# A change to a kernel

A Trainium2 kernel in Tile for eight cores. Each change is traced through the code before it is run; then its result is given, and at the end why.

## The inputs

From the reference program:

~~~python
kernel_name = 'mk_adaln_ffn_d2_seqx_r8_968af3'
~~~

The reference program's inputs, by name, type and shape, before any split over the cores:

~~~text
x: bfloat16 [32, 128, 128]
cond_512: bfloat16 [32, 64]
L0_cond_weight: bfloat16 [128, 128]
L0_cond_bias: bfloat16 [128]
L0_cond_affine_w: bfloat16 [128, 64]
L0_cond_affine_b: bfloat16 [128]
L0_ffn_Wg: bfloat16 [128, 8]
L0_ffn_W1: bfloat16 [8, 128, 176]
L0_ffn_W2: bfloat16 [8, 128, 176]
L0_ffn_W3: bfloat16 [8, 176, 128]
L0_ffn_Ws1: bfloat16 [128, 352]
L0_ffn_Ws2: bfloat16 [128, 352]
L0_ffn_Ws3: bfloat16 [352, 128]
L1_cond_down_project: bfloat16 [128, 32]
L1_cond_down_gamma: bfloat16 [64, 32]
L1_cond_down_beta: bfloat16 [64, 32]
L1_cond_up_project: bfloat16 [32, 128]
L1_cond_up_gamma: bfloat16 [64, 128]
L1_cond_up_beta: bfloat16 [64, 128]
L1_ffn_ln1_g: bfloat16 [128]
L1_ffn_ln1_b: bfloat16 [128]
L1_ffn_w_qkv: bfloat16 [128, 384]
L1_ffn_b_qkv: bfloat16 [384]
L1_ffn_w_o: bfloat16 [128, 128]
L1_ffn_b_o: bfloat16 [128]
L1_ffn_ln2_g: bfloat16 [128]
L1_ffn_ln2_b: bfloat16 [128]
L1_ffn_gate_w: bfloat16 [128, 8]
L1_ffn_gate_b: bfloat16 [8]
L1_ffn_W1: bfloat16 [8, 128, 512]
L1_ffn_b1: bfloat16 [8, 512]
L1_ffn_W2: bfloat16 [8, 512, 128]
L1_ffn_b2: bfloat16 [8, 128]
~~~

## The kernel

This version passes the check below.

~~~python
import functools
import numpy as np
import ml_dtypes
from contextlib import ExitStack
from concourse import bass, mybir
from concourse.libnrt import (TRN2_NUM_CORES_PER_NODE, PhysicalAddress, get_dma_mask_from_physical,
                              logical_to_physical_core_id)
F32 = mybir.dt.float32
BF16 = mybir.dt.bfloat16
ALU = mybir.AluOpType
ACT = mybir.ActivationFunctionType
AX = mybir.AxisListType
ALL = ("core_a", "core_b", "hbm")
def input_shard_spec():
    return {"x": (ALL, None, None), "cond_512": (ALL, None)}
def _const_table():
    p = np.arange(128)
    ident = np.eye(128, dtype=np.float32)
    fold = np.eye(128, dtype=np.float32)
    fold[127, :] = -1.0
    ejc = np.stack([np.where(p % 32 == 8 * j, -1.0, 0.0) for j in range(4)], axis=1)
    mask = np.stack([((p % 32) // 8 == j).astype(np.float32) for j in range(4)], axis=1)
    sel = np.zeros((128, 128), np.float32)
    for e in range(8):
        sel[e, 16 * e:16 * e + 16] = 1.0 / 16.0
    unit = np.zeros((128, 128), np.float32)
    unit[0, 127] = 1.0
    return (ident.astype(ml_dtypes.bfloat16),
            np.concatenate([fold, ejc, mask, sel, unit], axis=1).astype(ml_dtypes.bfloat16))
@functools.cache
def _phys(node_id_4):
    return [logical_to_physical_core_id(lg, node_id_4, trn_type="TRN2") for lg in range(TRN2_NUM_CORES_PER_NODE)]
def send_to_first(tc, cc, sem, every, mine):
    for arm in tc.SwitchCoreId([mybir.EngineType.Pool]):
        rank = arm.logical % 8
        phys = _phys(arm.node_id_4)
        first = (arm.logical - rank) % TRN2_NUM_CORES_PER_NODE
        dst = phys[first]
        pa = PhysicalAddress.from_phys(dst)
        cc.remote_dma(every[:, rank, :], mine, remote_sem=sem, pid=pa.pnc, routing_id=pa.rid,
                      dma_engine_mask=get_dma_mask_from_physical(phys[first + rank], dst))
        if rank == 0:
            total = sum(get_dma_mask_from_physical(phys[first + r], dst).bit_count() for r in range(8))
            cc.wait_inc(sem, total, acquire=[every])
def drain(*gens):
    for g in gens:
        for _ in g:
            pass
def weave(a, b, na=1, nb=1):
    live = [a, b]
    while live:
        for g, n in ((a, na), (b, nb)):
            if g in live:
                for _ in range(n):
                    if next(g, StopIteration) is StopIteration:
                        live.remove(g)
                        break
def kernel(tc, ins, outs):
    nc = tc.nc
    V, S, G, T, Y = nc.vector, nc.scalar, nc.gpsimd, nc.tensor, nc.sync
    out = outs[0]
    itab, ctab = [nc.inline_tensor(a, name=n) for a, n in zip(_const_table(), ("itab", "ctab"))]
    with ExitStack() as es:
        P1 = es.enter_context(tc.tile_pool(name="persist", bufs=1))
        W = es.enter_context(tc.tile_pool(name="work", bufs=2))
        H3 = es.enter_context(tc.tile_pool(name="hid", bufs=4))
        PA = es.enter_context(tc.tile_pool(name="psab", bufs=2, space=bass.MemoryType.PSUM))
        PM = es.enter_context(tc.tile_pool(name="psm", bufs=3, space=bass.MemoryType.PSUM))
        PS = es.enter_context(tc.tile_pool(name="pst", bufs=2, space=bass.MemoryType.PSUM))
        PC = es.enter_context(tc.tile_pool(name="psacc", bufs=1, space=bass.MemoryType.PSUM))
        def pt(name, shape, dt=BF16):
            return P1.tile(shape, dt, name=name)
        def wt(name, shape, dt=BF16):
            return W.tile(shape, dt, name=name, tag=name)
        def psa(shape=(128, 2, 256)):
            return PA.tile(list(shape), F32, name="ab", tag="ab")
        def psm(shape, dt=F32):
            return PM.tile(shape, dt, name="m", tag="m")
        def pss(shape, dt=F32):
            return PS.tile(shape, dt, name="t", tag="t")
        def row(name):
            return ins[name].rearrange("(o c) -> o c", o=1)
        def col(name):
            return ins[name].rearrange("(c o) -> c o", o=1)
        accs = PC.tile([128, 2, 256], F32, name="accs")
        identt = pt("identt", [128, 128])
        consts = pt("consts", [128, 392])
        cond = pt("cond", [4, 64])
        aw = pt("aw", [128, 64])
        wc = pt("wc", [128, 128])
        xtok = pt("xtok", [128, 4, 128])
        cA = pt("cA", [128, 2])
        cB = pt("cB", [128, 8])
        wg = pt("wg", [128, 8])
        ws1 = pt("ws1", [128, 384])
        ws2 = pt("ws2", [128, 384])
        ws3 = pt("ws3", [128, 3, 128])
        w1a = pt("w1a", [128, 8, 176])
        w2a = pt("w2a", [128, 8, 176])
        w3 = pt("w3", [128, 11, 128])
        dp = pt("dp", [128, 32])
        up = pt("up", [32, 128])
        gb = pt("gb", [64, 320])
        wqkv = pt("wqkv", [128, 384])
        wo = pt("wo", [128, 128])
        bo_row = pt("bo_row", [1, 128])
        gw = pt("gw", [128, 8])
        grow = pt("grow", [1, 8])
        m1 = pt("m1", [128, 8, 512])
        m2 = pt("m2", [128, 32, 128])
        b1r = pt("b1r", [1, 4096])
        b2 = pt("b2", [8, 128])
        Y.dma_start(out=cond[:], in_=ins["cond_512"][:, :])
        S.dma_start(out=aw[:], in_=ins["L0_cond_affine_w"][:, :])
        Y.dma_start(out=identt[:], in_=itab[:, :])
        S.dma_start(out=wc[:], in_=ins["L0_cond_weight"][:, :])
        G.dma_start(out=cA[:, 0:1], in_=col("L0_cond_affine_b"))
        G.dma_start(out=cA[:, 1:2], in_=col("L0_cond_bias"))
        xv = ins["x"].rearrange("s l c -> l s c")
        for h in range(2):
            Y.dma_start(out=xtok[:, 2 * h:2 * h + 2, :], in_=xv[:, 2 * h:2 * h + 2, :])
        Y.dma_start(out=ws1[:, 0:352], in_=ins["L0_ffn_Ws1"][:, :])
        Y.dma_start(out=ws2[:, 0:352], in_=ins["L0_ffn_Ws2"][:, :])
        for h in range(2):
            for w, n in ((w1a, "L0_ffn_W1"), (w2a, "L0_ffn_W2")):
                Y.dma_start(out=w[:, 4 * h:4 * h + 4, :], in_=ins[n][4 * h:4 * h + 4].rearrange("e c h -> c e h"))
        G.dma_start(out=wg[:], in_=ins["L0_ffn_Wg"][:, :])
        G.dma_start(out=gb[:, 0:32], in_=ins["L1_cond_down_gamma"][:, :])
        G.dma_start(out=gb[:, 32:64], in_=ins["L1_cond_down_beta"][:, :])
        G.dma_start(out=gb[:, 64:192], in_=ins["L1_cond_up_gamma"][:, :])
        Y.dma_start(out=ws3[:, 0:2, :], in_=ins["L0_ffn_Ws3"][0:256, :].rearrange("(c p) k -> p c k", p=128))
        Y.dma_start(out=ws3[0:96, 2, :], in_=ins["L0_ffn_Ws3"][256:352, :])
        Y.dma_start(out=w3[:], in_=ins["L0_ffn_W3"].rearrange("e h k -> (e h) k").rearrange("(p c) k -> p c k", c=11))
        Y.dma_start(out=consts[:], in_=ctab[:, :])
        Y.dma_start(out=wqkv[:], in_=ins["L1_ffn_w_qkv"][:, :])
        Y.dma_start(out=wo[:], in_=ins["L1_ffn_w_o"][:, :])
        ident = identt[:]
        fold = consts[:, 0:128]
        ejc = consts[:, 128:132]
        sel8 = consts[0:8, 136:264]
        unit = consts[0:1, 264:392]
        zeros = pt("zeros", [128, 128])
        V.memset(zeros[:], 0.0)
        warm = pt("warm", [128, 2], F32)
        S.activation(warm[:], zeros[:, 0:2], ACT.Silu)
        nhalf = pt("nhalf", [128, 4], F32)
        V.memset(nhalf[:], -0.5)
        ones1 = pt("ones1", [1, 128])
        V.memset(ones1[:], 1.0)
        V.memset(ws1[:, 352:384], 0.0)
        V.memset(ws2[:, 352:384], 0.0)
        V.memset(ws3[96:128, 2, :], 0.0)
        with tc.high_priority(offset=-3000):
            for _ in range(60):
                T.matmul(accs[:, 0, 0:128], zeros[:], zeros[:], start=True, stop=True)
        tr_ps = psm([128, 2, 128], BF16)
        T.transpose(tr_ps[0:64, 1, 0:4], cond[:], ident[0:4, 0:4])
        T.transpose(tr_ps[0:64, 0, :], aw[:], ident)
        wc_ps = psm([128, 128], BF16)
        T.transpose(wc_ps[:], wc[:], ident)
        awT = pt("awT", [64, 128])
        condT = pt("condT", [64, 4])
        wT = pt("wT", [128, 128])
        wT2 = pt("wT2", [128, 128], F32)
        V.tensor_copy(condT[:], tr_ps[0:64, 1, 0:4])
        V.tensor_copy(awT[:], tr_ps[0:64, 0, :])
        S.activation(wT2[:], wc_ps[:], ACT.Square)
        cAf = pt("cAf", [128, 2], F32)
        V.tensor_copy(cAf[:], cA[:])
        st_ps = pss([128, 8])
        T.matmul(st_ps[:, 0:4], awT[:], condT[:], start=True, stop=True)
        sT = pt("sT", [128, 4], F32)
        V.tensor_scalar(sT[:], st_ps[:, 0:4], 0.125, cAf[:, 0:1], ALU.mult, ALU.add)
        s2 = pt("s2", [128, 4], F32)
        V.tensor_tensor(s2[:], sT[:], sT[:], ALU.mult)
        V.tensor_copy(wT[:], wc_ps[:])
        d_ps = pss([128, 8])
        T.matmul(d_ps[:, 0:4], wT2[:], s2[:], start=True, stop=True)
        dd = pt("dd", [128, 4], F32)
        V.tensor_scalar(dd[:], d_ps[:, 0:4], 1e-8, None, ALU.add)
        dco = pt("dco", [128, 4], F32)
        G.tensor_tensor(dco[:], dd[:], nhalf[:], ALU.pow)
        G.dma_start(out=gb[:, 192:320], in_=ins["L1_cond_up_beta"][:, :])
        G.dma_start(out=dp[:], in_=ins["L1_cond_down_project"][:, :])
        G.dma_start(out=up[:], in_=ins["L1_cond_up_project"][:, :])
        for i, n in enumerate(["L1_ffn_ln1_g", "L1_ffn_ln1_b", "L1_ffn_ln2_g", "L1_ffn_ln2_b"]):
            G.dma_start(out=cB[:, i:i + 1], in_=col(n))
        G.dma_start(out=cB[:, 4:7], in_=ins["L1_ffn_b_qkv"].rearrange("(k c) -> c k", k=3))
        G.dma_start(out=bo_row[:], in_=row("L1_ffn_b_o"))
        G.dma_start(out=gw[:], in_=ins["L1_ffn_gate_w"][:, :])
        G.dma_start(out=grow[:], in_=row("L1_ffn_gate_b"))
        Y.dma_start(out=m1[:], in_=ins["L1_ffn_W1"].rearrange("e c h -> c e h"))
        Y.dma_start(out=b1r[:], in_=ins["L1_ffn_b1"].rearrange("e f -> (e f)").rearrange("(o f) -> o f", o=1))
        Y.dma_start(out=b2[:], in_=ins["L1_ffn_b2"][:, :])
        for h in range(2):
            Y.dma_start(out=m2[:, 16 * h:16 * h + 16, :],
                        in_=ins["L1_ffn_W2"][4 * h:4 * h + 4].rearrange("e f k -> (e f) k").rearrange("(c p) k -> p c k", p=128))
        weff = pt("weff", [128, 4, 128])
        for b in range(4):
            V.tensor_scalar(weff[:, b, :], wT[:], sT[:, b:b + 1], None, ALU.mult)
        xT = pt("xT", [128, 512])
        yf = pt("yf", [128, 512], F32)
        yT = pt("yT", [128, 512])
        for h in range(2):
            hs = slice(h * 256, h * 256 + 256)
            x_ps = psm([128, 256], BF16)
            for t in range(2):
                T.transpose(x_ps[:, t * 128:(t + 1) * 128], xtok[:, 2 * h + t, :], ident)
            S.copy(xT[:, hs], x_ps[:])
        for h in range(2):
            hs = slice(h * 256, h * 256 + 256)
            y_ps = psm([128, 256])
            for t in range(2):
                b = 2 * h + t
                sl = slice(b * 128, (b + 1) * 128)
                T.matmul(y_ps[:, t * 128:(t + 1) * 128], weff[:, b, :], xT[:, sl], start=True, stop=True)
            for t in range(2):
                b = 2 * h + t
                sl = slice(b * 128, (b + 1) * 128)
                if t == 0:
                    V.tensor_scalar(yf[:, sl], y_ps[:, 0:128], dco[:, b:b + 1], cAf[:, 1:2], ALU.mult, ALU.add)
                else:
                    S.activation(yf[:, sl], y_ps[:, 128:256], ACT.Identity, bias=cAf[:, 1:2], scale=dco[:, b:b + 1])
            V.tensor_scalar(yT[:, hs], yf[:, hs], 256.0, -256.0, ALU.min, ALU.max)
        w1p = pt("w1p", [128, 11, 128])
        w2p = pt("w2p", [128, 11, 128])
        def permute(h):
            for eng, dst, src in ((S.copy, w1p, w1a), (V.tensor_copy, w2p, w2a)):
                eng(dst[:, :, 64 * h:64 * h + 64],
                    src[:].rearrange("q e h -> q (e h)").rearrange("q (p c) -> q c p", c=11)[:, :, 64 * h:64 * h + 64])
        wd = pt("wd", [128, 4, 32])
        wu = pt("wu", [32, 4, 128])
        bor = pt("bor", [1, 128])
        zb = pt("zb", [128, 128])
        m1p = pt("m1p", [128, 8, 512])
        cBf = pt("cBf", [128, 8], F32)
        maskf = pt("maskf", [128, 4], F32)
        foldg = pt("foldg", [128, 128])
        g1c, b1c, g2c, b2c, bqc, bkc, bvc = [cBf[:, i:i + 1] for i in range(7)]
        def cond1():
            G.tensor_copy(cBf[:, 0:7], cB[:, 0:7])
            G.tensor_copy(maskf[:], consts[:, 132:136])
            dn_ps = pss([128, 4, 64])
            for b in range(4):
                T.matmul(dn_ps[:, b, :], condT[:, b:b + 1].broadcast_to([64, 128]), gb[:, 0:64], start=True, stop=True)
            dn = pt("dn", [128, 4, 64], F32)
            S.copy(dn[:], dn_ps[:])
            wdt = pt("wdt", [128, 4, 32], F32)
            G.tensor_tensor(wdt[:], dn[:, :, 0:32], dp[:].unsqueeze(1).broadcast_to([128, 4, 32]), ALU.mult)
            G.tensor_tensor(wd[:], wdt[:], dn[:, :, 32:64], ALU.add)
            yield
            us = pt("us", [32, 4, 256], F32)
            wut = pt("wut", [32, 4, 128], F32)
            for q in range(2):
                up_ps = psm([32, 2, 256])
                for i in range(2):
                    b = 2 * q + i
                    T.matmul(up_ps[:, i, :], condT[:, b:b + 1].broadcast_to([64, 32]), gb[:, 64:320], start=True, stop=True)
                bs = slice(2 * q, 2 * q + 2)
                S.copy(us[:, bs, :], up_ps[:])
                G.tensor_tensor(wut[:, bs, :], us[:, bs, 0:128], up[:].unsqueeze(1).broadcast_to([32, 2, 128]), ALU.mult)
                G.tensor_tensor(wu[:, bs, :], wut[:, bs, :], us[:, bs, 128:256], ALU.add)
                yield
            bo_ps = pss([1, 128])
            T.matmul(bo_ps[:], cB[:, 6:7], wo[:], start=True, stop=True)
            V.tensor_tensor(bor[:], bo_ps[:], bo_row[:], ALU.add)
            yield
        def fold1():
            G.tensor_scalar(foldg[:], fold, g2c, None, ALU.mult)
            G.tensor_copy(foldg[:, 127:128], cB[:, 3:4])
            for e in range(8):
                f_ps = psa((128, 512))
                T.matmul(f_ps[:], foldg[:], m1[:, e, :], start=True, stop=False)
                T.matmul(f_ps[:], unit, b1r[:, 512 * e:512 * e + 512], start=False, stop=True)
                S.copy(m1p[:, e, :], f_ps[:])
                yield
            z_ps = pss([128, 128])
            T.matmul(z_ps[:], sel8, b2[:], start=True, stop=True)
            S.copy(zb[:], z_ps[:])
            yield
        vaugs, mexps, nts = [], [], []
        for h in range(2):
            va = pt(f"vaug{h}", [128, 2, 16, 9])
            G.memset(va[:, :, :, 8:9], 1.0)
            me = pt(f"mexp{h}", [128, 2, 128])
            G.memset(me[:], 0.0)
            n2 = pt(f"n2{h}", [128, 2, 128])
            n2p = pt(f"n2p{h}", [128, 2, 128])
            G.memset(n2p[:], 1.0)
            vaugs.append(va)
            mexps.append(me)
            nts.append((n2, n2p))
        def gates(src, wmat, brow, box):
            lg_ps = pss([128, 2, 8])
            for t in range(2):
                T.matmul(lg_ps[:, t, :], src[:, t * 128:(t + 1) * 128], wmat, start=True, stop=brow is None)
                if brow is not None:
                    T.matmul(lg_ps[:, t, :], ones1[:], brow, start=False, stop=True)
            lg = wt("lg", [128, 2, 8], F32)
            V.tensor_copy(lg[:], lg_ps[:])
            mx = wt("mx", [128, 2, 8], F32)
            for t in range(2):
                V.max(mx[:, t, :], lg[:, t, :])
            df = wt("df", [128, 2], F32)
            V.tensor_tensor(df[:], mx[:, :, 0], mx[:, :, 1], ALU.subtract)
            th = wt("th", [128, 2], F32)
            S.activation(th[:], df[:], ACT.Tanh, scale=0.5)
            yield
            ga = wt("ga", [128, 2, 8], F32)
            gc = wt("gc", [128, 2, 8], F32)
            V.tensor_tensor(ga[:], lg[:], mx[:, :, 1:2].broadcast_to([128, 2, 8]), ALU.is_ge)
            V.tensor_tensor(gc[:], lg[:], mx[:, :, 0:1].broadcast_to([128, 2, 8]), ALU.is_ge)
            wl = wt("wl", [128, 2], F32)
            V.tensor_scalar(wl[:], th[:], -0.5, 0.5, ALU.mult, ALU.add)
            V.tensor_tensor(gc[:], gc[:], th[:].unsqueeze(2).broadcast_to([128, 2, 8]), ALU.mult)
            V.tensor_tensor(ga[:], ga[:], wl[:].unsqueeze(2).broadcast_to([128, 2, 8]), ALU.mult)
            ge = wt("ge", [128, 2, 128])
            V.tensor_tensor(ge[:].rearrange("p t (e r) -> p t e r", r=16),
                            ga[:].unsqueeze(3).broadcast_to([128, 2, 8, 16]),
                            gc[:].unsqueeze(3).broadcast_to([128, 2, 8, 16]), ALU.add)
            g_ps = pss([128, 256], BF16)
            for t in range(2):
                T.transpose(g_ps[:, t * 128:(t + 1) * 128], ge[:, t, :], ident)
            gt = wt("G", [128, 256])
            V.tensor_copy(gt[:], g_ps[:])
            box.append(gt)
            yield
        PAIRS = [(11, 12), (13, 0), (1, 2), (3, 4), (5, 6), (7, 8), (9, 10)]
        def ffn0(h, gbox, box):
            ts = slice(h * 256, (h + 1) * 256)
            y = yT[:, ts]
            acc = accs[:, h, :]
            def wts(c):
                if c < 11:
                    return w1p[:, c, :], w2p[:, c, :], w3[:, c, :]
                q = c - 11
                return ws1[:, 128 * q:128 * q + 128], ws2[:, 128 * q:128 * q + 128], ws3[:, q, :]
            def down(pair, hd):
                for i, c in enumerate(pair):
                    T.matmul(acc, wts(c)[2], hd[:, i, :], start=(c == 11 and h == 0), stop=(c == 10),
                             skip_group_check=True)
            late = None
            for k, pair in enumerate(PAIRS):
                pa = psa()
                pb = psm([128, 2, 256])
                for i, c in enumerate(pair):
                    T.matmul(pa[:, i, :], wts(c)[0], y, start=True, stop=True)
                for i, c in enumerate(pair):
                    T.matmul(pb[:, i, :], wts(c)[1], y, start=True, stop=True)
                sa = H3.tile([128, 2, 256], BF16, name="sa", tag="sa")
                hd = H3.tile([128, 2, 256], BF16, name="hd", tag="hd")
                S.activation(sa[:], pa[:], ACT.Silu)
                V.tensor_tensor(hd[:], sa[:], pb[:], ALU.mult)
                if late:
                    down(*late)
                i0 = 0 if pair[0] < 11 else 1
                if pair[1] < 11:
                    g0 = gbox[0]
                    V.tensor_tensor(hd[:, i0:2, :], hd[:, i0:2, :],
                                    g0[:].unsqueeze(1).broadcast_to([128, 2 - i0, 256]), ALU.mult)
                late = (pair, hd)
                yield
            down(*late)
            x1 = wt("x1", [128, 256])
            V.tensor_tensor(x1[:], acc, xT[:, ts], ALU.add)
            box.append(x1)
            yield
        def stats(src, nm):
            st = wt(nm + "st", [128, 2, 6], F32)
            mv = wt(nm + "mv", [128, 2, 2], F32)
            for t in range(2):
                V.bn_stats(st[:, t, :], src[:, t, :])
            for t in range(2):
                V.bn_aggr(mv[:, t, :], st[:, t, :])
            ve = wt(nm + "ve", [128, 2], F32)
            V.tensor_scalar(ve[:], mv[:, :, 1], 1e-5, None, ALU.add)
            rs = wt(nm + "rs", [128, 2], F32)
            G.tensor_tensor(rs[:], ve[:], nhalf[:, 0:2], ALU.pow)
            return mv, rs
        def attn_pre(h, x1, box):
            va, me = vaugs[h], mexps[h]
            dn = pss([32, 256])
            for t in range(2):
                T.matmul(dn[:, t * 128:(t + 1) * 128], wd[:, 2 * h + t, :], x1[:, t * 128:(t + 1) * 128], start=True, stop=True)
            act = wt("act", [32, 256])
            S.activation(act[:], dn[:], ACT.Relu)
            yield
            x2p = pss([128, 2, 128])
            for t in range(2):
                T.matmul(x2p[:, t, :], x1[:, t * 128:(t + 1) * 128], ident, start=True, stop=False)
                T.matmul(x2p[:, t, :], act[:, t * 128:(t + 1) * 128], wu[:, 2 * h + t, :], start=False, stop=True)
            x2 = wt("x2", [128, 2, 128], F32)
            S.copy(x2[:], x2p[:])
            mv, rs = stats(x2p, "l1")
            yield
            n = wt("n1", [128, 2, 128])
            for t in range(2):
                V.tensor_scalar(n[:, t, :], x2[:, t, :], mv[:, t, 0:1], rs[:, t:t + 1], ALU.subtract, ALU.mult)
            n_ps = pss([128, 256], BF16)
            for t in range(2):
                T.transpose(n_ps[:, t * 128:(t + 1) * 128], n[:, t, :], ident)
            hT = wt("hT", [128, 256])
            V.tensor_scalar(hT[:], n_ps[:], g1c, b1c, ALU.mult, ALU.add)
            yield
            qp = psm([128, 256])
            T.matmul(qp[:], wqkv[:, 0:128], hT[:], start=True, stop=True)
            kp = psm([128, 256])
            T.matmul(kp[:], wqkv[:, 128:256], hT[:], start=True, stop=True)
            vp = pss([128, 2, 128])
            for t in range(2):
                T.matmul(vp[:, t, :], hT[:, t * 128:(t + 1) * 128], wqkv[:, 256:384], start=True, stop=True)
            qb = wt("qb", [128, 2, 128])
            V.tensor_scalar(qb[:].rearrange("p s q -> p (s q)"), qp[:], bqc, None, ALU.add)
            kb = wt("kb", [128, 2, 128])
            S.activation(kb[:].rearrange("p s q -> p (s q)"), kp[:], ACT.Identity, bias=bkc)
            S.copy(va[:, :, :, 0:8], vp[:].rearrange("p s (h d) -> p s h d", d=8))
            qm = wt("qm", [128, 2, 4, 128])
            for j in range(4):
                V.tensor_scalar(qm[:, :, j, :], qb[:], maskf[:, j:j + 1], None, ALU.mult)
            yield
            for s in range(2):
                for gp in range(2):
                    sb = [psm([128, 4, 128]) for _ in range(2)]
                    for j in range(4):
                        for i in range(2):
                            r = slice(64 * gp + 32 * i, 64 * gp + 32 * i + 32)
                            T.matmul(sb[i][:, j, :], qm[r, s, j, :], kb[r, s, :], start=True, stop=True)
                    for i in range(2):
                        g = 2 * gp + i
                        V.reduce_max(me[:, s, :].rearrange("p (h d) -> p h d", d=8)[:, 4 * g:4 * g + 4, 0],
                                     sb[i][:], axis=AX.X)
                    yield
            box.append((x2, qm, kb))
        def attn_post(h, box, res):
            va, me = vaugs[h], mexps[h]
            x2, qm, kb = box[0]
            x3 = wt("x3", [128, 2, 128], F32)
            PTs = []
            for s in range(2):
                mt_ps = pss([128, 128], BF16)
                T.transpose(mt_ps[:], me[:, s, :], ident)
                mt = wt("mt", [128, 128])
                S.copy(mt[:], mt_ps[:])
                PT = wt("PT", [128, 4, 4, 128])
                PTs.append(PT)
                for gp in range(2):
                    rr = [slice(64 * gp + 32 * i, 64 * gp + 32 * i + 32) for i in range(2)]
                    sp = [psm([128, 4, 128]) for _ in range(2)]
                    for i in range(2):
                        T.matmul(sp[i][:].rearrange("p j q -> p (j q)"), kb[rr[i], s, :],
                                 qm[rr[i], s, :, :].rearrange("p j q -> p (j q)"), start=True, stop=False,
                                 skip_group_check=True)
                    for j in range(4):
                        for i in range(2):
                            T.matmul(sp[i][:, j, :], ejc[rr[i], j:j + 1].broadcast_to([32, 128]), mt[rr[i], :],
                                     start=False, stop=(j == 3), skip_group_check=True)
                    for i in range(2):
                        S.activation(PT[:, 2 * gp + i, :, :], sp[i][:], ACT.Exp, scale=float(1.0 / np.sqrt(8.0)))
                    yield
            for s in range(2):
                PT = PTs[s]
                op = pss([128, 16, 9])
                for hh in range(16):
                    T.matmul(op[:, hh, :], PT[:, hh // 4, hh % 4, :], va[:, s, hh, :], start=True, stop=True)
                rc = wt("rc", [128, 16], F32)
                V.reciprocal(rc[:], op[:, :, 8])
                ob = wt("ob", [128, 16, 8])
                V.tensor_tensor(ob[:], op[:, :, 0:8], rc[:].unsqueeze(2).broadcast_to([128, 16, 8]), ALU.mult)
                yield
                ot_ps = pss([128, 128], BF16)
                T.transpose(ot_ps[:], ob[:].rearrange("p h d -> p (h d)"), ident)
                oT = wt("oT", [128, 128])
                S.copy(oT[:], ot_ps[:])
                x3p = pss([128, 128])
                T.matmul(x3p[:], ones1[:], bor[:], start=True, stop=False)
                T.matmul(x3p[:], oT[:], wo[:], start=False, stop=True)
                V.tensor_tensor(x3[:, s, :], x3p[:], x2[:, s, :], ALU.add)
                yield
            mv, rs = stats(x3, "l2")
            n2, n2p = nts[h]
            for t in range(2):
                V.tensor_scalar(n2[:, t, :], x3[:, t, :], mv[:, t, 0:1], rs[:, t:t + 1], ALU.subtract, ALU.mult)
            G.tensor_copy(n2p[:, :, 0:127], n2[:, :, 0:127])
            yield
            n_ps = pss([128, 256], BF16)
            for t in range(2):
                T.transpose(n_ps[:, t * 128:(t + 1) * 128], n2[:, t, :], ident)
            h2T = wt("h2T", [128, 256])
            V.tensor_scalar(h2T[:], n_ps[:], g2c, b2c, ALU.mult, ALU.add)
            p_ps = pss([128, 256], BF16)
            for t in range(2):
                T.transpose(p_ps[:, t * 128:(t + 1) * 128], n2p[:, t, :], ident)
            nT = wt("nT", [128, 256])
            S.copy(nT[:], p_ps[:])
            yield
            gbox = []
            yield from gates(h2T, gw[:], grow[:], gbox)
            res.append((x3, nT, gbox[0]))
        def moe(h, x1, res, mines):
            x3, nT, g1 = res[0]
            acc = accs[:, h, :].rearrange("p (t c) -> p t c", t=2)
            for t in range(2):
                sl = slice(t * 128, (t + 1) * 128)
                T.matmul(acc[:, t, :], x1[:, sl], ident, start=(t == 0 and h == 0), stop=False, skip_group_check=True)
                T.matmul(acc[:, t, :], g1[:, sl], zb[:], start=False, stop=False, skip_group_check=True)
            late = []
            def down(c0, hd):
                for t in range(2):
                    for i in range(2):
                        T.matmul(acc[:, t, :], hd[:, i, t * 128:(t + 1) * 128], m2[:, c0 + i, :], start=False,
                                 stop=(c0 + i == 31), skip_group_check=True)
            for e in range(8):
                gps = pss([128, 256])
                T.matmul(gps[:], ident[:, 16 * e:16 * e + 1].broadcast_to([128, 128]), g1[:], start=True, stop=True)
                xe = H3.tile([128, 256], BF16, name="xe", tag="xe")
                V.tensor_tensor(xe[:], nT[:], gps[:], ALU.mult)
                for q in range(2):
                    k = 2 * e + q
                    u = psa() if h == 0 or k % 2 else psm([128, 2, 256])
                    for i in range(2):
                        c = 2 * q + i
                        T.matmul(u[:, i, :], m1p[:, e, 128 * c:128 * c + 128], xe[:], start=True, stop=True)
                    hd = H3.tile([128, 2, 256], BF16, name="mh", tag="mh")
                    if k % 4 == 3 if h == 0 else k % 8 in (2, 5, 7):
                        V.tensor_scalar(hd[:], u[:], 0.0, None, ALU.max)
                    else:
                        S.activation(hd[:], u[:], ACT.Relu)
                    if len(late) >= 2:
                        down(*late.pop(0))
                    late.append((4 * e + 2 * q, hd))
                yield
            for one in late:
                down(*one)
            for t in range(2):
                V.tensor_tensor(mines[:, t, :], acc[:, t, :], x3[:, t, :], ALU.add)
            yield
        everyA = pt("everyA", [128, 8, 256])
        everyB = [pt(f"everyB{s}", [128, 8, 128]) for s in range(2)]
        for e in (everyA, *everyB):
            G.memset(e[:], 0.0)
        mineA = pt("mineA", [128, 2, 128])
        mineB = pt("mineB", [128, 2, 128])
        ov = out.rearrange("(r q s) l c -> q s l r c", r=8, q=2)
        with tc.collective(replica_groups=[list(range(8))], shared_outs=[e[:] for e in (everyA, *everyB)], sems=3) as cc:
            g0a, g0b, x1a, x1b = [], [], [], []
            fa, fb = ffn0(0, g0a, x1a), ffn0(1, g0b, x1b)
            permute(0)
            next(fa)
            next(fb)
            permute(1)
            weave(gates(yT[:, 0:256], wg[:], None, g0a), gates(yT[:, 256:512], wg[:], None, g0b))
            weave(fa, cond1())
            ba, bb, ra, rb = [], [], [], []
            drain(attn_pre(0, x1a[0], ba), fb)
            weave(attn_post(0, ba, ra), attn_pre(1, x1b[0], bb))
            drain(attn_post(1, bb, rb), fold1())
            drain(moe(0, x1a[0], ra, mineA))
            send_to_first(tc, cc, cc.sems[0], everyA[:], mineA[:].rearrange("p s c -> p (s c)"))
            ev = everyA[:].rearrange("p r (s c) -> p r s c", s=2)
            for s in range(2):
                Y.dma_start(out=ov[0, s], in_=ev[:, :, s, :])
            drain(moe(1, x1b[0], rb, mineB))
            for s in range(2):
                send_to_first(tc, cc, cc.sems[1 + s], everyB[s][:], mineB[:, s, :])
                (Y if s == 0 else S).dma_start(out=ov[1, s], in_=everyB[s][:])
~~~

## The check

Each version is built for the chip and then run in the instruction-level simulator with its race detector on. The run must end, and the outputs must be finite and agree with the reference within bounds. A version can fail by a data race, a semaphore race, a deadlock, NaN or inf, wrong values, a read of memory that it has not written, or a refusal by the build. The simulator fills memory that was never written with NaN and refuses most reads of bytes that still belong to an earlier tile. Tile gives a tile its slot at its first write; tiles of one tag take their slots in the order in which the code first writes them, while other ready work may be reordered; a deadlock over slots is found when the kernel is built.

## Change 1, to the kernel above

~~~diff
--- before.py
+++ after.py
@@ -42,6 +42,10 @@
         if rank == 0:
             total = sum(get_dma_mask_from_physical(phys[first + r], dst).bit_count() for r in range(8))
             cc.wait_inc(sem, total, acquire=[every])
+def after(tc, inst, prev):
+    tc.add_manual_dep(inst.ins, prev.ins.name,
+                      mybir.DependencyInfo(mybir.DependencyClass.NoSync, mybir.DependencyReason.DATA),
+                      reason="queue order")
 def drain(*gens):
     for g in gens:
         for _ in g:
@@ -220,14 +224,17 @@
                 if t == 0:
                     V.tensor_scalar(yf[:, sl], y_ps[:, 0:128], dco[:, b:b + 1], cAf[:, 1:2], ALU.mult, ALU.add)
                 else:
-                    S.activation(yf[:, sl], y_ps[:, 128:256], ACT.Identity, bias=cAf[:, 1:2], scale=dco[:, b:b + 1])
-            V.tensor_scalar(yT[:, hs], yf[:, hs], 256.0, -256.0, ALU.min, ALU.max)
+                    yact = S.activation(yf[:, sl], y_ps[:, 128:256], ACT.Identity, bias=cAf[:, 1:2],
+                                        scale=dco[:, b:b + 1])
+            ylast = V.tensor_scalar(yT[:, hs], yf[:, hs], 256.0, -256.0, ALU.min, ALU.max)
         w1p = pt("w1p", [128, 11, 128])
         w2p = pt("w2p", [128, 11, 128])
         def permute(h):
-            for eng, dst, src in ((S.copy, w1p, w1a), (V.tensor_copy, w2p, w2a)):
-                eng(dst[:, :, 64 * h:64 * h + 64],
-                    src[:].rearrange("q e h -> q (e h)").rearrange("q (p c) -> q c p", c=11)[:, :, 64 * h:64 * h + 64])
+            for eng, dst, src, prev in ((S.copy, w1p, w1a, yact), (V.tensor_copy, w2p, w2a, ylast)):
+                inst = eng(dst[:, :, 64 * h:64 * h + 64],
+                           src[:].rearrange("q e h -> q (e h)").rearrange("q (p c) -> q c p", c=11)[:, :, 64 * h:64 * h + 64])
+                if h == 1:
+                    after(tc, inst, prev)
         wd = pt("wd", [128, 4, 32])
         wu = pt("wu", [32, 4, 128])
         bor = pt("bor", [1, 128])
@@ -296,8 +303,7 @@
                 T.matmul(lg_ps[:, t, :], src[:, t * 128:(t + 1) * 128], wmat, start=True, stop=brow is None)
                 if brow is not None:
                     T.matmul(lg_ps[:, t, :], ones1[:], brow, start=False, stop=True)
-            lg = wt("lg", [128, 2, 8], F32)
-            V.tensor_copy(lg[:], lg_ps[:])
+            lg = lg_ps
             mx = wt("mx", [128, 2, 8], F32)
             for t in range(2):
                 V.max(mx[:, t, :], lg[:, t, :])
@@ -325,6 +331,7 @@
             V.tensor_copy(gt[:], g_ps[:])
             box.append(gt)
             yield
+        last_silu = [None]
         PAIRS = [(11, 12), (13, 0), (1, 2), (3, 4), (5, 6), (7, 8), (9, 10)]
         def ffn0(h, gbox, box):
             ts = slice(h * 256, (h + 1) * 256)
@@ -342,22 +349,22 @@
             late = None
             for k, pair in enumerate(PAIRS):
                 pa = psa()
-                pb = psm([128, 2, 256])
+                pb = psm([128, 2, 256]) if h == 0 else psa()
                 for i, c in enumerate(pair):
                     T.matmul(pa[:, i, :], wts(c)[0], y, start=True, stop=True)
                 for i, c in enumerate(pair):
                     T.matmul(pb[:, i, :], wts(c)[1], y, start=True, stop=True)
                 sa = H3.tile([128, 2, 256], BF16, name="sa", tag="sa")
                 hd = H3.tile([128, 2, 256], BF16, name="hd", tag="hd")
-                S.activation(sa[:], pa[:], ACT.Silu)
+                last_silu[0] = S.activation(sa[:], pa[:], ACT.Silu)
                 V.tensor_tensor(hd[:], sa[:], pb[:], ALU.mult)
                 if late:
                     down(*late)
                 i0 = 0 if pair[0] < 11 else 1
                 if pair[1] < 11:
                     g0 = gbox[0]
-                    V.tensor_tensor(hd[:, i0:2, :], hd[:, i0:2, :],
-                                    g0[:].unsqueeze(1).broadcast_to([128, 2 - i0, 256]), ALU.mult)
+                    (G if h == 1 and k % 2 == 0 else V).tensor_tensor(
+                        hd[:, i0:2, :], hd[:, i0:2, :], g0[:].unsqueeze(1).broadcast_to([128, 2 - i0, 256]), ALU.mult)
                 late = (pair, hd)
                 yield
             down(*late)
@@ -377,88 +384,82 @@
             rs = wt(nm + "rs", [128, 2], F32)
             G.tensor_tensor(rs[:], ve[:], nhalf[:, 0:2], ALU.pow)
             return mv, rs
-        def attn_pre(h, x1, box):
-            va, me = vaugs[h], mexps[h]
-            dn = pss([32, 256])
-            for t in range(2):
-                T.matmul(dn[:, t * 128:(t + 1) * 128], wd[:, 2 * h + t, :], x1[:, t * 128:(t + 1) * 128], start=True, stop=True)
-            act = wt("act", [32, 256])
-            S.activation(act[:], dn[:], ACT.Relu)
-            yield
-            x2p = pss([128, 2, 128])
-            for t in range(2):
-                T.matmul(x2p[:, t, :], x1[:, t * 128:(t + 1) * 128], ident, start=True, stop=False)
-                T.matmul(x2p[:, t, :], act[:, t * 128:(t + 1) * 128], wu[:, 2 * h + t, :], start=False, stop=True)
-            x2 = wt("x2", [128, 2, 128], F32)
-            S.copy(x2[:], x2p[:])
-            mv, rs = stats(x2p, "l1")
-            yield
-            n = wt("n1", [128, 2, 128])
-            for t in range(2):
-                V.tensor_scalar(n[:, t, :], x2[:, t, :], mv[:, t, 0:1], rs[:, t:t + 1], ALU.subtract, ALU.mult)
-            n_ps = pss([128, 256], BF16)
-            for t in range(2):
-                T.transpose(n_ps[:, t * 128:(t + 1) * 128], n[:, t, :], ident)
-            hT = wt("hT", [128, 256])
-            V.tensor_scalar(hT[:], n_ps[:], g1c, b1c, ALU.mult, ALU.add)
-            yield
-            qp = psm([128, 256])
-            T.matmul(qp[:], wqkv[:, 0:128], hT[:], start=True, stop=True)
-            kp = psm([128, 256])
-            T.matmul(kp[:], wqkv[:, 128:256], hT[:], start=True, stop=True)
-            vp = pss([128, 2, 128])
-            for t in range(2):
-                T.matmul(vp[:, t, :], hT[:, t * 128:(t + 1) * 128], wqkv[:, 256:384], start=True, stop=True)
-            qb = wt("qb", [128, 2, 128])
-            V.tensor_scalar(qb[:].rearrange("p s q -> p (s q)"), qp[:], bqc, None, ALU.add)
-            kb = wt("kb", [128, 2, 128])
-            S.activation(kb[:].rearrange("p s q -> p (s q)"), kp[:], ACT.Identity, bias=bkc)
-            S.copy(va[:, :, :, 0:8], vp[:].rearrange("p s (h d) -> p s h d", d=8))
-            qm = wt("qm", [128, 2, 4, 128])
-            for j in range(4):
-                V.tensor_scalar(qm[:, :, j, :], qb[:], maskf[:, j:j + 1], None, ALU.mult)
-            yield
-            for s in range(2):
-                for gp in range(2):
-                    sb = [psm([128, 4, 128]) for _ in range(2)]
-                    for j in range(4):
-                        for i in range(2):
-                            r = slice(64 * gp + 32 * i, 64 * gp + 32 * i + 32)
-                            T.matmul(sb[i][:, j, :], qm[r, s, j, :], kb[r, s, :], start=True, stop=True)
+        SC = float(1.0 / np.sqrt(8.0))
+        class Attn:
+            def __init__(self, h, x1):
+                self.h, self.x1 = h, x1
+                self.va, self.me = vaugs[h], mexps[h]
+                self.x3 = wt("x3", [128, 2, 128], F32)
+                self.PT, self.mt = {}, {}
+            def pre(self):
+                h, x1, va = self.h, self.x1, self.va
+                dn = pss([32, 256])
+                for t in range(2):
+                    T.matmul(dn[:, t * 128:(t + 1) * 128], wd[:, 2 * h + t, :], x1[:, t * 128:(t + 1) * 128], start=True, stop=True)
+                act = wt("act", [32, 256])
+                S.activation(act[:], dn[:], ACT.Relu)
+                x2p = pss([128, 2, 128])
+                for t in range(2):
+                    T.matmul(x2p[:, t, :], x1[:, t * 128:(t + 1) * 128], ident, start=(t == 0), stop=False, skip_group_check=True)
+                for t in range(2):
+                    T.matmul(x2p[:, t, :], act[:, t * 128:(t + 1) * 128], wu[:, 2 * h + t, :], start=False, stop=True,
+                             skip_group_check=True)
+                mv, rs = stats(x2p, "l1")
+                x2 = self.x2 = wt("x2", [128, 2, 128], F32)
+                S.copy(x2[:], x2p[:])
+                n = wt("n1", [128, 2, 128])
+                for t in range(2):
+                    V.tensor_scalar(n[:, t, :], x2[:, t, :], mv[:, t, 0:1], rs[:, t:t + 1], ALU.subtract, ALU.mult)
+                n_ps = pss([128, 256], BF16)
+                for t in range(2):
+                    T.transpose(n_ps[:, t * 128:(t + 1) * 128], n[:, t, :], ident)
+                hT = wt("hT", [128, 256])
+                V.tensor_scalar(hT[:], n_ps[:], g1c, b1c, ALU.mult, ALU.add)
+                qp = psm([128, 256])
+                T.matmul(qp[:], wqkv[:, 0:128], hT[:], start=True, stop=True)
+                kp = psm([128, 256])
+                T.matmul(kp[:], wqkv[:, 128:256], hT[:], start=True, stop=True)
+                vp = pss([128, 2, 128])
+                for t in range(2):
+                    T.matmul(vp[:, t, :], hT[:, t * 128:(t + 1) * 128], wqkv[:, 256:384], start=True, stop=True)
+                qb = wt("qb", [128, 2, 128])
+                V.tensor_scalar(qb[:].rearrange("p s q -> p (s q)"), qp[:], bqc, None, ALU.add)
+                kb = self.kb = wt("kb", [128, 2, 128])
+                S.activation(kb[:].rearrange("p s q -> p (s q)"), kp[:], ACT.Identity, bias=bkc)
+                S.copy(va[:, :, :, 0:8], vp[:].rearrange("p s (h d) -> p s h d", d=8))
+                qm = self.qm = wt("qm", [128, 2, 4, 128])
+                for j in range(4):
+                    V.tensor_scalar(qm[:, :, j, :], qb[:], maskf[:, j:j + 1], None, ALU.mult)
+            def score(self, s, g):
+                r = slice(32 * g, 32 * g + 32)
+                sb = psm([128, 4, 128])
+                for j in range(4):
+                    T.matmul(sb[:, j, :], self.qm[r, s, j, :], self.kb[r, s, :], start=True, stop=True)
+                V.reduce_max(self.me[:, s, :].rearrange("p (h d) -> p h d", d=8)[:, 4 * g:4 * g + 4, 0], sb[:], axis=AX.X)
+            def maxT(self, s):
+                mt_ps = pss([128, 128], BF16)
+                T.transpose(mt_ps[:], self.me[:, s, :], ident)
+                self.mt[s] = wt("mt", [128, 128])
+                S.copy(self.mt[s][:], mt_ps[:])
+                self.PT[s] = wt("PT", [128, 4, 4, 128])
+            def expT(self, s, gp):
+                kb, qm, mt = self.kb, self.qm, self.mt[s]
+                rr = [slice(64 * gp + 32 * i, 64 * gp + 32 * i + 32) for i in range(2)]
+                sp = [psm([128, 4, 128]) for _ in range(2)]
+                for i in range(2):
+                    T.matmul(sp[i][:].rearrange("p j q -> p (j q)"), kb[rr[i], s, :],
+                             qm[rr[i], s, :, :].rearrange("p j q -> p (j q)"), start=True, stop=False,
+                             skip_group_check=True)
+                for j in range(4):
                     for i in range(2):
-                        g = 2 * gp + i
-                        V.reduce_max(me[:, s, :].rearrange("p (h d) -> p h d", d=8)[:, 4 * g:4 * g + 4, 0],
-                                     sb[i][:], axis=AX.X)
-                    yield
-            box.append((x2, qm, kb))
-        def attn_post(h, box, res):
-            va, me = vaugs[h], mexps[h]
-            x2, qm, kb = box[0]
-            x3 = wt("x3", [128, 2, 128], F32)
-            PTs = []
-            for s in range(2):
-                mt_ps = pss([128, 128], BF16)
-                T.transpose(mt_ps[:], me[:, s, :], ident)
-                mt = wt("mt", [128, 128])
-                S.copy(mt[:], mt_ps[:])
-                PT = wt("PT", [128, 4, 4, 128])
-                PTs.append(PT)
-                for gp in range(2):
-                    rr = [slice(64 * gp + 32 * i, 64 * gp + 32 * i + 32) for i in range(2)]
-                    sp = [psm([128, 4, 128]) for _ in range(2)]
-                    for i in range(2):
-                        T.matmul(sp[i][:].rearrange("p j q -> p (j q)"), kb[rr[i], s, :],
-                                 qm[rr[i], s, :, :].rearrange("p j q -> p (j q)"), start=True, stop=False,
-                                 skip_group_check=True)
-                    for j in range(4):
-                        for i in range(2):
-                            T.matmul(sp[i][:, j, :], ejc[rr[i], j:j + 1].broadcast_to([32, 128]), mt[rr[i], :],
-                                     start=False, stop=(j == 3), skip_group_check=True)
-                    for i in range(2):
-                        S.activation(PT[:, 2 * gp + i, :, :], sp[i][:], ACT.Exp, scale=float(1.0 / np.sqrt(8.0)))
-                    yield
-            for s in range(2):
-                PT = PTs[s]
+                        T.matmul(sp[i][:, j, :], ejc[rr[i], j:j + 1].broadcast_to([32, 128]), mt[rr[i], :],
+                                 start=False, stop=(j == 3), skip_group_check=True)
+                for i in range(2):
+                    e = S.activation(self.PT[s][:, 2 * gp + i, :, :], sp[i][:], ACT.Exp, scale=SC)
+                    if self.h == 0 and s == 0:
+                        after(tc, e, last_silu[0])
+            def value(self, s):
+                PT, va = self.PT[s], self.va
                 op = pss([128, 16, 9])
                 for hh in range(16):
                     T.matmul(op[:, hh, :], PT[:, hh // 4, hh % 4, :], va[:, s, hh, :], start=True, stop=True)
@@ -466,7 +467,6 @@
                 V.reciprocal(rc[:], op[:, :, 8])
                 ob = wt("ob", [128, 16, 8])
                 V.tensor_tensor(ob[:], op[:, :, 0:8], rc[:].unsqueeze(2).broadcast_to([128, 16, 8]), ALU.mult)
-                yield
                 ot_ps = pss([128, 128], BF16)
                 T.transpose(ot_ps[:], ob[:].rearrange("p h d -> p (h d)"), ident)
                 oT = wt("oT", [128, 128])
@@ -474,30 +474,29 @@
                 x3p = pss([128, 128])
                 T.matmul(x3p[:], ones1[:], bor[:], start=True, stop=False)
                 T.matmul(x3p[:], oT[:], wo[:], start=False, stop=True)
-                V.tensor_tensor(x3[:, s, :], x3p[:], x2[:, s, :], ALU.add)
-                yield
-            mv, rs = stats(x3, "l2")
-            n2, n2p = nts[h]
-            for t in range(2):
-                V.tensor_scalar(n2[:, t, :], x3[:, t, :], mv[:, t, 0:1], rs[:, t:t + 1], ALU.subtract, ALU.mult)
-            G.tensor_copy(n2p[:, :, 0:127], n2[:, :, 0:127])
-            yield
-            n_ps = pss([128, 256], BF16)
-            for t in range(2):
-                T.transpose(n_ps[:, t * 128:(t + 1) * 128], n2[:, t, :], ident)
-            h2T = wt("h2T", [128, 256])
-            V.tensor_scalar(h2T[:], n_ps[:], g2c, b2c, ALU.mult, ALU.add)
-            p_ps = pss([128, 256], BF16)
-            for t in range(2):
-                T.transpose(p_ps[:, t * 128:(t + 1) * 128], n2p[:, t, :], ident)
-            nT = wt("nT", [128, 256])
-            S.copy(nT[:], p_ps[:])
-            yield
-            gbox = []
-            yield from gates(h2T, gw[:], grow[:], gbox)
-            res.append((x3, nT, gbox[0]))
-        def moe(h, x1, res, mines):
-            x3, nT, g1 = res[0]
+                V.tensor_tensor(self.x3[:, s, :], x3p[:], self.x2[:, s, :], ALU.add)
+            def post(self):
+                x3 = self.x3
+                mv, rs = stats(x3, "l2")
+                n2, n2p = nts[self.h]
+                for t in range(2):
+                    V.tensor_scalar(n2[:, t, :], x3[:, t, :], mv[:, t, 0:1], rs[:, t:t + 1], ALU.subtract, ALU.mult)
+                G.tensor_copy(n2p[:, :, 0:127], n2[:, :, 0:127])
+                n_ps = pss([128, 256], BF16)
+                for t in range(2):
+                    T.transpose(n_ps[:, t * 128:(t + 1) * 128], n2[:, t, :], ident)
+                h2T = wt("h2T", [128, 256])
+                V.tensor_scalar(h2T[:], n_ps[:], g2c, b2c, ALU.mult, ALU.add)
+                p_ps = pss([128, 256], BF16)
+                for t in range(2):
+                    T.transpose(p_ps[:, t * 128:(t + 1) * 128], n2p[:, t, :], ident)
+                self.nT = wt("nT", [128, 256])
+                S.copy(self.nT[:], p_ps[:])
+                gbox = []
+                drain(gates(h2T, gw[:], grow[:], gbox))
+                self.g1 = gbox[0]
+        def moe(h, at, mines):
+            x1, x3, nT, g1 = at.x1, at.x3, at.nT, at.g1
             acc = accs[:, h, :].rearrange("p (t c) -> p t c", t=2)
             for t in range(2):
                 sl = slice(t * 128, (t + 1) * 128)
@@ -510,7 +509,7 @@
                         T.matmul(acc[:, t, :], hd[:, i, t * 128:(t + 1) * 128], m2[:, c0 + i, :], start=False,
                                  stop=(c0 + i == 31), skip_group_check=True)
             for e in range(8):
-                gps = pss([128, 256])
+                gps = psa((128, 256))
                 T.matmul(gps[:], ident[:, 16 * e:16 * e + 1].broadcast_to([128, 128]), g1[:], start=True, stop=True)
                 xe = H3.tile([128, 256], BF16, name="xe", tag="xe")
                 V.tensor_tensor(xe[:], nT[:], gps[:], ALU.mult)
@@ -536,8 +535,9 @@
             yield
         everyA = pt("everyA", [128, 8, 256])
         everyB = [pt(f"everyB{s}", [128, 8, 128]) for s in range(2)]
-        for e in (everyA, *everyB):
-            G.memset(e[:], 0.0)
+        with tc.high_priority(offset=-600):
+            for e in (everyA, *everyB):
+                G.memset(e[:], 0.0)
         mineA = pt("mineA", [128, 2, 128])
         mineB = pt("mineB", [128, 2, 128])
         ov = out.rearrange("(r q s) l c -> q s l r c", r=8, q=2)
@@ -548,18 +548,48 @@
             next(fa)
             next(fb)
             permute(1)
-            weave(gates(yT[:, 0:256], wg[:], None, g0a), gates(yT[:, 256:512], wg[:], None, g0b))
+            drain(gates(yT[:, 0:256], wg[:], None, g0a))
             weave(fa, cond1())
-            ba, bb, ra, rb = [], [], [], []
-            drain(attn_pre(0, x1a[0], ba), fb)
-            weave(attn_post(0, ba, ra), attn_pre(1, x1b[0], bb))
-            drain(attn_post(1, bb, rb), fold1())
-            drain(moe(0, x1a[0], ra, mineA))
+            drain(gates(yT[:, 256:512], wg[:], None, g0b))
+            A = Attn(0, x1a[0])
+            A.pre()
+            for g in range(4):
+                A.score(0, g)
+            drain(fb)
+            B = Attn(1, x1b[0])
+            A.maxT(0)
+            for gp in range(2):
+                A.expT(0, gp)
+                for i in range(2):
+                    A.score(1, 2 * gp + i)
+            B.pre()
+            A.value(0)
+            A.maxT(1)
+            for gp in range(2):
+                A.expT(1, gp)
+                for i in range(2):
+                    B.score(0, 2 * gp + i)
+            A.value(1)
+            B.maxT(0)
+            A.post()
+            for gp in range(2):
+                B.expT(0, gp)
+                for i in range(2):
+                    B.score(1, 2 * gp + i)
+            drain(fold1())
+            B.value(0)
+            B.maxT(1)
+            for gp in range(2):
+                B.expT(1, gp)
+            B.value(1)
+            B.post()
+            drain(moe(0, A, mineA))
             send_to_first(tc, cc, cc.sems[0], everyA[:], mineA[:].rearrange("p s c -> p (s c)"))
             ev = everyA[:].rearrange("p r (s c) -> p r s c", s=2)
             for s in range(2):
                 Y.dma_start(out=ov[0, s], in_=ev[:, :, s, :])
-            drain(moe(1, x1b[0], rb, mineB))
+            drain(moe(1, B, mineB))
             for s in range(2):
                 send_to_first(tc, cc, cc.sems[1 + s], everyB[s][:], mineB[:, s, :])
+            for s in range(2):
                 (Y if s == 0 else S).dma_start(out=ov[1, s], in_=everyB[s][:])
~~~

### Trace

1. The hunks in order.
- `after` adds a NoSync edge between two instructions.
- `yact`/`ylast` keep handles, and `permute(1)` gets an edge to each.
- `gates`: `lg = lg_ps`, so the logits stay in the `t` tag (2 banks).
- `ffn0`: `pb` moves to tag `ab` for h=1, `last_silu` is recorded, and some gate multiplies move to Pool.
- `Attn` replaces `attn_pre`/`attn_post`. `x2p` gets one `start`, scores run one group at a time, and the first Exps get an edge.
- `moe` takes an `Attn`, and `gps` moves from `t` to `ab`.
- The memsets of `everyA`/`everyB` get `offset=-600`.
- The driver is reordered, and both last sends precede both output DMAs.

2. Edges. Can `after` close a cycle? After the loop, `yact` is the ScalarE Identity of h=1,t=1 and `ylast` is the VectorE clamp of h=1. `permute(1)` issues `S.copy` and `V.tensor_copy`, the same engines in the same order. The copies read `w1a`/`w2a` and write `w1p`/`w2p`, and nothing that `yact` or `ylast` depends on reads those. For the Exps, `last_silu[0]` is read after `drain(fb)`, so it is the Silu of h=1,k=6. That Silu needs `yT`, `w1p`, an `ab` slot and an `sa` slot. None of these waits on A's exponentials, since h=1 now takes no `m` tile. No cycle. ScalarE's queue is strict FIFO per the Trainium skill's TensorE page, so an order-only edge suits it; no data passes along it.

3. `gates`. Is every operand legal from PSUM? `V.max(mx[:, t, :], lg[:, t, :])` has one PSUM input. `ga` and `gc` each take `lg` from PSUM and a broadcast of `mx` from SBUF. The PSUM page of the Trainium skill allows at most one tensor input from PSUM per VectorE instruction; each has one. Outputs are SBUF. With `brow`, t=0 runs start then add, then t=1 starts: bits of t=0 are cleared after its sum is complete, and the data stays. Slots: `lg_ps` is last read by `gc`'s compare, which precedes the write of `g_ps`. At most two `t` tiles are live, and `gates` is drained rather than woven, so no third intrudes.

4. `ffn0` slots. `next(fa)` takes `ab` #0 and one `m`; `next(fb)` takes `ab` #1 (`pa`) and #2 (`pb`). #2 needs #0 released, by fa's Silu, which reads only #0. fa k=1 takes #3 after fb's first Silu frees #1. Middle trip fb k=3: `pa` waits for the Silu of k=2 and `pb` for its multiply; both precede. Last trip k=6 is the same. For `hd` (4 slots): fa k=0, fb k=0, fa k=1, fa k=2, then fa k=3 needs fa k=0, released by `down` during k=1. fb's held `hd` is slot 1, and the sixth tile (fa k=4) wants a free one: fa k=1 was released by `down` in k=2. If slots were strictly rotated, the sixth would want fb's, but slots come from a free pool, and the old order also held fb's `hd` across fa.

5. Gate data. fa k=1 reads `gbox[0]` after `drain(gates(... g0a))`; fb k=1 reads after g0b's drain. Present in both. Pool multiplies fall on h=1, k=2,4,6 with `i0=0`: `hd` and `g0` are SBUF bf16, with no PSUM operand. The VectorE writer, the Pool rewrite and the matmul reader are tracked by Tile.

6. `accs`. `start=(c == 11 and h == 0)` fires in fa's k=1 `down`, and fb's first `down` comes in its k=1 after all of fa, so the one clear precedes h=1's columns. In `moe(0)` the identity matmul with `start` comes after fb's `x1` add has been traced; it clears bits and leaves data. `moe(1)` never starts, and its first matmul per column finds a clear bit and overwrites.

7. `x2p`. Is t=1 correct with `start=False`? Order: t=0 identity with start clears the whole 2 KiB bank over 4 quadrants; t=1 identity meets clear bits on columns 128..255 and overwrites; then both `act` products add. TensorE writes land in issue order, and same-bank TensorE pairs keep queue order. Correct sums. `stats` on VectorE and the `x2` copy on ScalarE share the bank; Tile serializes them.

8. Scores and maxima. `A.score(0, g)` for g=0..3 writes `me[:,0,:]` heads 4g..4g+3; `A.maxT(0)` follows. In the next loop `score(1, 2*gp+i)` gives g=0,1,2,3, then `A.maxT(1)`. B's slice 0 is complete before `B.maxT(0)`, and slice 1 before `B.maxT(1)`. Each `score` holds one bank and one row group; a neighbouring row group gets another live `m` tile, and reuse waits for `reduce_max`. `expT` holds two of three banks, in different tiles for its two row groups.

9. Two-slot tags. `mt` and `PT` are first written in order A0, A1, B0, B1. B0 needs A0 freed: last reads are `A.expT(0,1)` and `A.value(0)`, both earlier. B1 needs A1: `A.expT(1,1)` and `A.value(1)`, earlier. `x3`, `x2`, `kb`, `qm`, `nT`, `x1` have two tiles each. `G` has four: a, b, A, B; A's waits for fa, B's for fb, both finished. `x3` slice 0 and 1 are written by `value` before `post` reads them; `self.x2` is set in `pre`, before `value`. Nothing is read unwritten.

10. `t` order across A and B: each method writes and consumes its tiles in sequence, so tile i's release depends only on earlier lines. In `moe`, `gps` is consumed by `xe` before the second following `ab` tile is needed. `cBf`, `wd`, `wu`, `bor` come from `cond1`, exhausted before `A.pre`; `m1p` and `zb` from `fold1`, before `moe`.

11. Collective. Could late memsets overwrite remote data? The memsets are still traced before `tc.collective`, which lists these tiles in `shared_outs`, and remain writes to the same tiles; priority alters choice among ready work, not dependencies. Sends use `sems[1]` and `sems[2]`, each with its own total; `acquire=[every]` orders each output DMA behind its wait. Moving DMA 0 after send 1 delays it only.

12. Space: the tags of PSUM stay 2+3+2+1 = 8 banks; SBUF loses `lg`.

13. The riskiest new access is t=1 of `x2p` without `start`, closed by `start=(t == 0)` issued first into the same bank. Slot order between A and B is next, and it closes in step 9. The forecast is a pass, with residual doubt about slots the scheduler hands out.

Verdict before the run: it passes the check (chance of passing: 86 in 100).

### Result

The version passed the check.

## Why change 1 passed

A near version read memory that it had not written, or went out of bounds:

~~~text
concourse.bass_interp.WorkerFailure: Worker process crashed during simulation: 5 (exit code 1)
Worker 5 raised RuntimeError: Attempt to read data for sbuf tensor everyA_333 (id: 68) accessed memory that's uninitialized
~~~

From that version to this one:

~~~diff
--- before.py
+++ after.py
@@ -536,4 +536,7 @@
         everyA = pt("everyA", [128, 8, 256])
         everyB = [pt(f"everyB{s}", [128, 8, 128]) for s in range(2)]
+        with tc.high_priority(offset=-600):
+            for e in (everyA, *everyB):
+                G.memset(e[:], 0.0)
         mineA = pt("mineA", [128, 2, 128])
         mineB = pt("mineB", [128, 2, 128])
~~~

The version passes because every core writes `everyA` and `everyB` before it reads them. Sends go to one core only: `dst = phys[first]`, so remote data arrive at rank 0 of each group of eight. The output DMAs stand outside that branch: `Y.dma_start(out=ov[0, s], in_=ev[:, :, s, :])` is issued on all eight cores. On the other seven, the only writer of those bytes is `G.memset(e[:], 0.0)`.

The near version lacks exactly that loop, and its run stops on worker 5 with a read of `everyA_333` that is "uninitialized". Worker 5 is likely a core that receives nothing; the message does not name the rank or the reading instruction, which is likely the first output DMA.

Here `offset=-600` alters only priority. The memsets still precede `tc.collective`, which lists the tiles in `shared_outs`, and the local DMA depends on the local memset. On rank 0, `cc.wait_inc(sem, total, acquire=[every])` makes the later read wait for the announced count. The deciding rule, that a read needs an earlier write, comes from the check and the message. The pass shows nothing about the chip.

The trace in hindsight. The forecast was right. Step 11 came nearest: it kept the memsets before `tc.collective`, but asked only whether they could overwrite remote data. It never asked who writes `everyA` on the seven cores that receive nothing, so the risk shown by the near version was left unweighed; step 13 ranked `x2p` first instead. Step 4's close on the sixth `hd` tile partly leaned on the old order. The pass settles the doubt about slots in step 13 for this build and simulator.

To carry over. When a change moves or re-prioritises a memset of a buffer that remote sends fill on one core only, check which instruction writes that buffer on every other core that still reads it.
